# A change to a kernel

A Trainium2 kernel in raw Bass. Each change is traced through the code before it is run; then its result is given, and at the end why.

## The inputs

The reference program's inputs, by name, type and shape:

~~~text
x: float32 [8, 128, 128]
ctx_768: float32 [8, 128, 96]
mask_BxS_bf1: bool [8, 128]
mask_BxS2_bf1: bool [8, 128]
mask_BxS2_bk0: bool [8, 128]
L0_attn_Wq: float32 [128, 1024]
L0_attn_Wk: float32 [128, 1024]
L0_attn_Wv: float32 [128, 1024]
L0_attn_Wo: float32 [1024, 128]
L0_xattn_Wq: float32 [128, 512]
L0_xattn_Wk: float32 [96, 512]
L0_xattn_Wv: float32 [96, 512]
L0_xattn_Wout: float32 [512, 128]
L0_xattn_bout: float32 [128]
L0_ffn_router_w: float32 [8, 128]
L0_ffn_w1: float32 [8, 128, 512]
L0_ffn_b1: float32 [8, 512]
L0_ffn_w2: float32 [8, 512, 128]
L0_ffn_b2: float32 [8, 128]
L1_attn_Wq: float32 [16, 128, 64]
L1_attn_Wk: float32 [16, 128, 64]
L1_attn_Wv: float32 [16, 128, 64]
L1_attn_proj_w: float32 [128, 1024]
L1_attn_proj_b: float32 [128]
L1_xattn_Wq: float32 [128, 128]
L1_xattn_Wk: float32 [96, 128]
L1_xattn_Wv: float32 [96, 128]
L1_xattn_W_film_in: float32 [128, 256]
L1_xattn_b_film_in: float32 [256]
L1_xattn_W_film_out: float32 [128, 256]
L1_xattn_b_film_out: float32 [256]
L1_xattn_g_norm_in: float32 [128]
L1_xattn_b_norm_in: float32 [128]
L1_xattn_g_norm_out: float32 [128]
L1_xattn_b_norm_out: float32 [128]
L1_xattn_g_ffn: float32 [128]
L1_xattn_b_ffn: float32 [128]
L1_xattn_W1: float32 [128, 512]
L1_xattn_b1: float32 [512]
L1_xattn_W2: float32 [512, 128]
L1_xattn_b2: float32 [128]
L1_xattn_log_dt: float32 [128]
L1_xattn_A_re: float32 [128, 64]
L1_xattn_A_im: float32 [128, 64]
L1_xattn_C_re: float32 [128, 64]
L1_xattn_C_im: float32 [128, 64]
L1_xattn_D_skip: float32 [128]
L1_xattn_mod_gate: float32 []
L1_ffn_wqkv: float32 [2, 128, 1536]
L1_ffn_q_scale: float32 [2, 64]
L1_ffn_k_scale: float32 [2, 64]
L1_ffn_wo: float32 [2, 512, 128]
L1_ffn_ln_g: float32 [2, 128]
L1_ffn_ln_b: float32 [2, 128]
L1_ffn_w1: float32 [2, 128, 682]
L1_ffn_b1: float32 [2, 682]
L1_ffn_w2: float32 [2, 341, 128]
L1_ffn_b2: float32 [2, 128]
L2_attn_Wq: float32 [128, 128]
L2_attn_bq: float32 [128]
L2_attn_Wk: float32 [128, 128]
L2_attn_bk: float32 [128]
L2_attn_Wv: float32 [128, 128]
L2_attn_bv: float32 [128]
L2_attn_Wo: float32 [128, 128]
L2_attn_bo: float32 [128]
L2_attn_rel_k_emb: float32 [257, 8]
L2_attn_rel_v_emb: float32 [257, 8]
L2_xattn_Wq: float32 [128, 128]
L2_xattn_Wk: float32 [96, 128]
L2_xattn_Wv: float32 [96, 128]
L2_xattn_Wo: float32 [128, 128]
L2_ffn_gate_w: float32 [128, 8]
L2_ffn_w1: float32 [8, 128, 512]
L2_ffn_w2: float32 [8, 512, 128]
L3_attn_Wq_down: float32 [128, 1024]
L3_attn_Wk_down: float32 [128, 1024]
L3_attn_Wv_down: float32 [128, 1024]
L3_attn_Wq_up_c: float32 [64, 4]
L3_attn_Wq_up_e: float32 [64, 4]
L3_attn_Wk_up_c: float32 [64, 4]
L3_attn_Wk_up_e: float32 [64, 4]
L3_attn_Wv_up: float32 [64, 8]
L3_attn_Wc: float32 [128, 128]
L3_xattn_ln_x_g: float32 [96]
L3_xattn_ln_x_b: float32 [96]
L3_xattn_ln_l_g: float32 [128]
L3_xattn_ln_l_b: float32 [128]
L3_xattn_qn_g: float32 [64]
L3_xattn_kn_g: float32 [64]
L3_xattn_Wq: float32 [128, 128]
L3_xattn_Wkv: float32 [256, 96]
L3_xattn_Wlkv: float32 [256, 128]
L3_xattn_Wo: float32 [128, 128]
L3_xattn_bo: float32 [128]
L3_ffn_w_g: float32 [128, 8]
L3_ffn_c_fc: float32 [8, 128, 512]
L3_ffn_c_proj: float32 [8, 512, 128]
~~~

## The kernel

This version passes the check below. Parts that the changes do not touch are left out, as marked.

~~~python
# ... lines 1 to 3 stand in the diff
from concourse import mybir
LAYERS = (0, 1, 2, 3, 4, 5, 6, 7, 8, 9, 10, 11)
ALU = mybir.AluOpType
ACT = mybir.ActivationFunctionType
F32 = mybir.dt.float32
BF16 = mybir.dt.bfloat16
AX_X = mybir.AxisListType.X
ds = bass.ds
P = 128
B = 8
PAIRS = B // 2
D = 128
CTX = 96
BANK = 512
BIG = 3.0e38
FAR = 2.0 ** 100
class Marks:
    def __init__(self, sem, names, base=0):
        self.sem, self.names, self.now, self.base = sem, list(names), 0, base
        self.last_turn, self.left_out = None, []
        assert len(set(self.names)) == len(self.names)
    def leave_out(self, turn, names):
        self.last_turn, self.left_out = turn, [n for n in names if n in self.names]
    def turn(self):
        return len(self.names)
    def credit(self, eng, upto=None):
        until = len(self.names) if upto is None else self.names.index(upto)
        if until > self.now:
            if self.now:
                eng.wait_ge(self.sem, self.now)
            eng.sem_inc(self.sem, until - self.now)
        self.now = until
    def mark(self, name):
        while self.now >= 2 * len(self.names) and self.names[self.now % len(self.names)] in self.left_out:
            self.now += 1
        assert self.names[self.now % len(self.names)] == name, (self.names[self.now % len(self.names)], name)
        self.now += 1
        return 1
    def at(self, name, it=0):
        place = self.names.index(name)
        if isinstance(it, int) and it == self.last_turn:
            place -= sum(n in self.left_out for n in self.names[:place])
        return (it + 1) * len(self.names) + (self.base + place + 1)
class Core:
# ... lines 48 to 55 left out
    def marks(self, name, names):
        return Marks(self.sem(name), names)
    def count(self, name):
        if name not in self.counts:
            self.counts[name] = Count(self.sem(name))
        self.counts[name].base = self.counts[name].raised
        return self.counts[name]
    def loop_marks(self, name, names, loops):
        count = self.count(name)
# ... lines 65 to 74 left out
        self.tensor, self.at = tensor, 0
# ... lines 76 to 85 left out
def layernorm_all(core, tag, src=None, out=None, outT=None, gain=None, bias=None, width=D,
                  turn=True):
    nc = core.nc
    src = core.x if src is None else src
# ... lines 90 to 93 left out
    V = core.ln_marks("dve", ["half"] + stats(0) + stats(1) + [f"xn{b}" for b in range(B)]
                      + (["out1"] if turn else []))
    G = core.ln_marks("pool", ["rstd0", "rstd1"])
    T = core.ln_marks("pe", [f"t{b}" for b in range(B)] if turn else [])
    A = core.ln_marks("act", ["out0"] if turn else [])
# ... lines 99 to 102 left out
            nc.vector.memset(ve[:, B:], -0.5).then_inc(V.sem, V.mark("half"))
# ... lines 104 to 127 left out
        def _(pool):
            for n, half in enumerate(HALVES):
                pool.wait_ge(V.sem, V.at(f"eps{n}", -1))
                rows = slice(half[0], half[-1] + 1)
                nc.gpsimd.tensor_tensor(rstd[:, rows], ve[:, rows], ve[:, B:B + len(half)], ALU.pow) \
                    .then_inc(G.sem, G.mark(f"rstd{n}"))
        @block.tensor
        def _(pe):
            for b in range(B if turn else 0):
                pe.wait_ge(V.sem, V.at(f"xn{b}", -1))
                nc.tensor.transpose(core.ps[b // 4][0:width, (b % 4) * P:(b % 4 + 1) * P], out[:, b, 0:width],
                                    core.ident[:, :]).then_inc(T.sem, T.mark(f"t{b}"))
# ... lines 140 to 143 left out
            act.wait_ge(T.sem, T.at("t3", -1))
# ... lines 145 to 151 left out
    def __init__(self, core, c, groups, keys, V, A, G, T, banks_s, banks_t, mask=None):
        self.core, self.nc, self.groups, self.keys = core, core.nc, groups, keys
        self.V, self.A, self.G, self.T = V, A, G, T
        self.banks_s, self.banks_t, self.mask = banks_s, banks_t, mask
        self.ahead = len(banks_s)
        self.hd = BANK // keys
        self.prob = c.take(self.ahead, BANK)
        self.probT = c.take(2, BANK)
        self.masked = c.take(self.ahead, BANK) if mask is not None else None
        self.top = c.take(self.ahead, self.hd)
        self.total = c.take(self.ahead, self.hd)
        self.inv = c.take(self.ahead, self.hd)
# ... lines 164 to 170 left out
            pe.wait_ge(self.V.sem, self.before(self.V, "mask", g - self.ahead, it))
        else:
            pe.wait_ge(self.A.sem, self.before(self.A, "exp", g - self.ahead, it))
        bank = self.core.ps[self.banks_s[u]]
# ... lines 175 to 177 left out
    def pe_scores_read(self, pe, it):
        m, name = (self.V, "mask") if self.mask is not None else (self.A, "exp")
        pe.wait_ge(m.sem, m.at(f"{name}{len(self.groups) - 1}", it))
# ... lines 181 to 183 left out
        src = self.core.ps[self.banks_s[u]][:, :]
# ... lines 185 to 198 left out
        src = self.masked[:, u, :] if self.mask is not None else self.core.ps[self.banks_s[u]][:, :]
# ... lines 200 to 204 left out
    def dve_recip(self, dve, it, g):
        u = g % self.ahead
        dve.wait_ge(self.A.sem, self.A.at(f"exp{g}", it))
        dve.wait_ge(self.G.sem, self.before(self.G, "norm", g - self.ahead, it))
        self.nc.vector.reciprocal(self.inv[:, u, :], self.total[:, u, :]) \
            .then_inc(self.V.sem, self.V.mark(f"inv{g}"))
# ... lines 211 to 216 left out
    def pe_turn(self, pe, it, g):
        pe.wait_ge(self.G.sem, self.G.at(f"norm{g}", it))
        pe.wait_ge(self.V.sem, self.before(self.V, "pT", g - 2, it))
        bank = self.core.ps[self.banks_t[g % 2]]
        for j in range(BANK // P):
            mm = self.nc.tensor.transpose(bank[:, j * P:(j + 1) * P], self.prob[:, g % self.ahead, j * P:(j + 1) * P],
                                          self.core.ident[:, :])
        mm.then_inc(self.T.sem, self.T.mark(f"t{g}"))
    def dve_copy(self, dve, it, g):
        u = g % 2
        dve.wait_ge(self.T.sem, self.T.at(f"t{g}", it))
        dve.wait_ge(self.T.sem, self.before(self.T, "o", g - 2, it))
        self.nc.vector.tensor_copy(self.probT[:, u, :], self.core.ps[self.banks_t[u]][:, :]) \
            .then_inc(self.V.sem, self.V.mark(f"pT{g}"))
# ... lines 231 to 250 left out
    def run_pe(self, pe, it, before_turns=None, before_values=None):
# ... lines 252 to 279 left out
    def run_pool(self, pool, it):
        for g in range(len(self.groups)):
            self.pool_norm(pool, it, g)
def for_heads(bias, n=4):
    return bias.unsqueeze(1).broadcast_to([bias.shape[0], n, bias.shape[1]])
def names_of(groups, masked, ahead):
    probe = Softmax.__new__(Softmax)
    probe.groups, probe.mask, probe.ahead = [None] * groups, (True if masked else None), ahead
    return probe.names()
def attention_by_pairs(core, tag, c, names, heads, make, wq, wk, wv, wo, src, rows, scale,
                       bq=None, bk=None, bv=None, bo=None, key_bias=None):
    nc, ps = core.nc, core.ps
    CH = 4
    Q_BANKS, K_BANKS, V_BANKS, Y_BANKS = (4, 5), (6, 7), (0, 1), (2, 3)
    qT, kT, v = c.take(CH, 2 * P), c.take(CH, 2 * P), c.take(2, BANK)
    src2, oT = c.take(2 * P), c.take(2, BANK)
# ... lines 296 to 300 left out
    V = core.marks(f"{tag}_dve", vs + ["q0", "q1", "v1", "x0", "x1"])
    A = core.marks(f"{tag}_act", as_ + ["k0", "k1", "oT0", "oT1", "v0"])
    G = core.marks(f"{tag}_pool", gs + ["src"] + (["bias"] if key_bias is not None else []))
    T = core.marks(f"{tag}_pe", ts[:cut] + ["q0", "q1", "k0", "k1"] + ts[cut:] + ["v0", "v1", "y0", "y1"])
    for m in (V, A, G, T):
        m.leave_out(PAIRS - 1, ["q0", "q1", "k0", "k1", "v0", "v1", "src", "bias"])
    sm = make(heads(qT, kT, v), V, A, G, T, pair_bias)
    def pair(a, it):
        return a[:, ds(it * (2 * P) + 2 * P, 2 * P)]
    def turns(eng, turn):
        with eng.Fori(0, PAIRS - 1) as it:
            turn(it, True)
        turn(PAIRS - 1, False)
    with nc.Block(tag, no_gpsimd_drain=True) as block:
# ... lines 315 to 318 left out
                    pool.wait_ge(T.sem, T.at("v1", it - 1))
                nc.gpsimd.tensor_copy(src2[:rows, :], pair(src[:rows], it)).then_inc(G.sem, G.mark("src"))
# ... lines 321 to 324 left out
                        .then_inc(G.sem, G.mark("bias"))
            def turn(it, more):
                sm.run_pool(pool, it)
                if more:
                    next_pair(it)
# ... lines 330 to 343 left out
                pe.wait_ge(G.sem, G.at("src", it))
# ... lines 345 to 353 left out
                    pe.wait_ge(A.sem, A.at("v0", it - 1))
                    pe.wait_ge(V.sem, V.at("v1", it - 1))
# ... lines 356 to 361 left out
                pe.wait_ge(V.sem, V.at("q1", it - 1))
                pe.wait_ge(A.sem, A.at("k1", it - 1))
# ... lines 364 to 383 left out
        def _(act):
            def keys_out(it):
                for half in range(2):
# ... lines 387 to 390 left out
                    else:
                        for i in range(2):
                            a = nc.scalar.activation(kT[:, 2 * half + i, :],
                                                     ps[K_BANKS[half]][:, i * 2 * P:(i + 1) * 2 * P], ACT.Identity,
                                                     bias=bk[:, 2 * half + i:2 * half + i + 1])
                    a.then_inc(A.sem, A.mark(f"k{half}"))
            def values_out(it):
                act.wait_ge(T.sem, T.at("v0", it))
                nc.scalar.copy(v[:, 0, :], ps[V_BANKS[0]][:, :]).then_inc(A.sem, A.mark("v0"))
# ... lines 400 to 416 left out
        def _(dve):
# ... lines 418 to 430 left out
                dve.wait_ge(T.sem, T.at("v1", it))
                nc.vector.tensor_copy(v[:, 1, :], ps[V_BANKS[1]][:, :]).then_inc(V.sem, V.mark("v1"))
            def turn(it, more):
                if key_bias is not None:
                    dve.wait_ge(G.sem, G.at("bias", it - 1))
# ... lines 436 to 439 left out
                for u in range(2):
                    dve.wait_ge(T.sem, T.at(f"y{u}", it))
                    xr = core.x[:, ds(it * 2 + u, 1), :].rearrange("p a d -> p (a d)")
# ... lines 443 to 449 left out
def layer_l0_xattn(core, tag, w):
    ps = core.ps
    H, K = 8, 64
    CH = H * K // P
    c = Carve(core.scratch)
    wq, wk, wv = w.take(H * K), w.take(H * K), w.take(H * K)
    wo, bo = w.take(CH, D), w.take(D)
    def heads(qT, kT, v):
        groups = []
        for u in range(2):
            for par in range(2):
                rows, tok = slice(K * par, K * par + K), slice(u * P, u * P + P)
# ... lines 462 to 471 left out
def small_groups(qT, kT, v, ps, o_banks):
    groups = []
    for u in range(2):
        for j in range(4):
            part, tok = slice(32 * j, 32 * j + 8), slice(u * P, u * P + P)
            groups.append(dict(
                q=[qT[part, i, tok] for i in range(4)], k=[kT[part, i, tok] for i in range(4)],
                v=[v[:, u, (4 * i + j) * 32:(4 * i + j + 1) * 32] for i in range(4)],
                o=[ps[o_banks[u]][32 * j:32 * j + 32, i * P:(i + 1) * P] for i in range(4)]))
    return groups
# ... lines 482 to 492 stand in the diff
        self.core, self.nc = core, core.nc
        self.src, self.out = core.x if src is None else src, core.xn if out is None else out
        self.halves = 0 if earlier is None else earlier.halves + 2
        counts = [core.count(f"norm_{n}") for n in self.EVENTS] if earlier is None else earlier.counts
        self.counts = counts
        self.stats, self.aggr, self.eps, self.rstd, self.xn, self.turned = counts
    def batch(self, count, b):
        return count.at(self.halves * (B // 2) + b)
    def half(self, count, h):
        return count.at(self.halves + h)
    def dve_stats(self, dve, h):
        nc, core, half = self.nc, self.core, B // 2
        st, mv, ve = core.ln_st, core.ln_mv, core.ln_ve
        for b in range(half * h, half * h + half):
            nc.vector.bn_stats(st[:, b, :], self.src[:, b, :]).then_inc(self.stats.sem, self.stats.up())
# ... lines 508 to 514 left out
        core, half = self.core, B // 2
# ... lines 516 to 520 left out
    def dve(self, dve):
        for h in range(2):
            self.dve_stats(dve, h)
        for h in range(2):
            self.dve_xn(dve, h)
    def pool(self, pool, h):
        core, half = self.core, B // 2
        pool.wait_ge(self.eps.sem, self.half(self.eps, h))
        rows = slice(half * h, half * h + half)
        self.nc.gpsimd.tensor_tensor(core.ln_rstd[:, rows], core.ln_ve[:, rows], core.ln_half[:, rows], ALU.pow) \
            .then_inc(self.rstd.sem, self.rstd.up())
    def pe(self, pe, h, bank):
        for b in range(B // 2 * h, B // 2 * (h + 1)):
            pe.wait_ge(self.xn.sem, self.batch(self.xn, b))
            t = self.nc.tensor.transpose(self.core.ps[bank][:, b % 4 * P:(b % 4 + 1) * P], self.out[:, b, :],
                                         self.core.ident[:, :])
        t.then_inc(self.turned.sem, self.turned.up())
class SmallHeads:
    STEPS = 2 * B
    EVENTS = ("scores", "tops", "shifted", "turned", "exped", "valued", "outs", "back", "inverse", "normed",
              "turned_out", "outT", "projected", "added")
    def __init__(self, core, c, wo, more=None, o=None):
        self.core, self.nc, self.wo = core, core.nc, wo
# ... lines 544 to 546 left out
        self.qT, self.km = c.take(B * P), c.take(4, B * P)
        self.vaug = c.take(B * 16, 9).rearrange("p (b h) d -> p b h d", h=16)
        self.shift, self.top = c.take(4, BANK), c.take(4, 4)
        self.prob = self.take_prob(c)
        m = more if more is not None else c
        self.oT, self.inv, self.o2 = m.take(BANK), m.take(2, 16), m.take(2, P)
# ... lines 553 to 561 left out
    def by_head(self, ap):
        return ap.rearrange("p (h k) -> p h k", h=4)
# ... lines 564 to 567 left out
    def pe_products(self, pe, p, start, stop):
        b = p // 2
        for n in (2 * p, 2 * p + 1):
            rows = slice(32 * (n % 4), 32 * (n % 4) + 32)
# ... lines 572 to 575 left out
    def pe_masks(self, pe, p, bias):
        for n in (2 * p, 2 * p + 1):
            on, mask = bias(p // 2, n % 4)
# ... lines 579 to 670 left out
    def act_exp(self, act, p, scale):
        for n in (2 * p, 2 * p + 1):
            act.wait_ge(self.turned.sem, self.turned.at(n))
            self.nc.scalar.activation(self.prob_of(n), self.by_head(self.core.ps[4 + n % 2][:, :]), ACT.Exp, scale=scale) \
                .then_inc(self.exped.sem, self.exped.up())
# ... lines 676 to 690 left out
    nc, ps, norm = core.nc, core.ps, NormInBlock(core)
    c = Carve(core.scratch)
    wq, wk, wv, wo, of_four = w.take(P), w.take(P), w.take(P), w.take(D), w.take(4)
    sm = SmallHeads(core, c, wo)
    keys = c.take(BANK)
    ones_set, keys_made, values_made, keys_out, keys_read, keys_out1, values_out, x_out, queries_made, queries_out = (
        core.count(n) for n in ("ones_set", "keys_made", "values_made", "keys_out", "keys_read",
                                                "keys_out1", "values_out", "x_out", "queries_made", "queries_out"))
    half = lambda h: slice(h * BANK, h * BANK + BANK)
# ... lines 700 to 770 left out
    nc, ps, norm = core.nc, core.ps, NormInBlock(core)
# ... lines 772 to 775 left out
    sm = SmallHeads(core, c, wc)
# ... lines 777 to 779 left out
    (ones_set, eff_made, eff_out, x_out, made, rotated, k_summed, q_summed, keys_out, values_made, values_out) = (
        core.count(n) for n in ("ones_set", "eff_made", "eff_out", "x_out", "made", "rotated",
                                                "k_summed", "q_summed", "keys_out", "values_made", "values_out"))
    half = lambda h: slice(h * BANK, h * BANK + BANK)
# ... lines 784 to 878 left out
        self.eng, self.chain, self.n = eng, chain, 0
# ... lines 880 to 886 left out
def mixture(core, tag, c, w1, w2, act_func, gates, b1=None, aside=None):
    nc, ps, x = core.nc, core.ps, core.x
# ... lines 889 to 893 left out
    V = core.loop_marks("mixture_dve", ["gate"] + [f"acc{n}" for n in range(U)], E // 2)
    A = core.loop_marks("mixture_act", (["bias"] if b1 is not None else []) + [f"h{n}" for n in range(U * HC)], E // 2)
    T = core.loop_marks("mixture_pe", [m for n in range(U) for m in [f"u{n * HC + i}" for i in range(HC)]
                                 + ([f"y{n - 1}"] if n else [])] + [f"y{U - 1}"], E // 2)
# ... lines 898 to 900 left out
        def _(sp):
            with sp.Fori(0, E // 2) as it:
                for s in range(2):
                    sp.wait_ge(T.sem, T.at(f"y{2 * s + 1}", it - 1))
                    sp.dma_start(wa[s], w1[ds(it * 2 + s, 1)].rearrange("e p f -> p (e f)")).then_inc(loads[s].sem, 16)
                    sp.dma_start(wb[s].rearrange("p c d -> p (c d)"),
                                 w2[ds(it * 2 + s, 1)].rearrange("e p f -> p (e f)")).then_inc(loads[s].sem, 16)
        @block.gpsimd
        def _(pool):
            if aside is not None:
                aside(pool)
# ... lines 912 to 1016 left out
        def _(pe):
            pe_logits(core, pe, tag, wr, logits_done)
        @block.scalar
        def _(act):
            act.wait_ge(shifted.sem, shifted.at(0))
            nc.scalar.activation(prob, prob, ACT.Exp).then_inc(exp_done.sem, exp_done.up())
# ... lines 1023 to 1057 left out
        def _(act):
            act.wait_ge(shifted.sem, shifted.at(0))
            nc.scalar.activation(prob, prob, ACT.Exp).then_inc(exp_done.sem, exp_done.up())
# ... lines 1061 to 1125 left out
        def _(act):
            act.wait_ge(shifted.sem, shifted.at(0))
            nc.scalar.activation(prob, prob, ACT.Exp).then_inc(exp_done.sem, exp_done.up())
# ... lines 1129 to 1153 left out
def layer_l0_attn(core, tag, w):
    nc, ps = core.nc, core.ps
    CH = 8
# ... lines 1157 to 1174 left out
    def bank(u, n):
        return ps[4 * u + n]
    with nc.Block(tag, no_gpsimd_drain=True) as block:
# ... lines 1178 to 1262 left out
        def _(dve):
            dve.sem_inc(V.sem, V.turn())
            dve.wait_ge(zeroed, 1)
            with dve.Fori(0, PAIRS) as it:
                for u in range(2):
                    dve.wait_ge(T.sem, T.at(f"k{u}", it))
                    for half, m in enumerate(("maxA", "maxB")):
                        nc.vector.tensor_reduce(top[:, u, 4 * half:4 * half + 4],
                                                bank(u, half)[:, :].rearrange("p (a b) -> p a b", a=4), AX_X,
                                                ALU.max, negate=True).then_inc(V.sem, V.mark(f"{m}{u}"))
                for u in range(2):
                    dve.wait_ge(A.sem, A.at(f"exp{u}", it))
                    nc.vector.reciprocal(inv[:, u, :], tot[:, u, :]).then_inc(V.sem, V.mark(f"inv{u}"))
                    dve.wait_ge(T.sem, T.at(f"t{u}", it))
                    nc.vector.tensor_copy(ekT[u][:, 0:BANK], bank(u, 2)[:, :]).then_inc(V.sem, V.mark(f"tA{u}"))
# ... lines 1278 to 1292 left out
                for u in range(2):
                    nc.vector.tensor_tensor(gg[u][:, 4:8, :], bank(u, 1)[:, :].rearrange("p (a b) -> p a b", a=4),
                                            inv[:, u, 4:8].unsqueeze(2).broadcast_to([P, 4, P]),
# ... lines 1296 to 1298 left out
                    nc.vector.tensor_copy(mm_[u], bank(u, 2)[:, 0:P]).then_inc(V.sem, V.mark(f"m{u}"))
                for u in range(2):
                    dve.wait_ge(T.sem, T.at(f"y{u}", it))
# ... lines 1302 to 1472 stand in the diff
    c = Carve(core.scratch)
    wqk, wvl = w.take(2 * P), w.take(P)
    wkc, wvc = w.take(P), w.take(P)
# ... lines 1476 to 1482 left out
    qT, kT, v = c.take(2, P), c.take(2, 2 * P), c.take(2, 2 * P)
    oT = c.take(2, P)
# ... lines 1485 to 1488 left out
    G = core.marks(f"{tag}_pool", ["copies", "root0", "root1"] + gs)
    T = core.marks(f"{tag}_pe", ["p0", "p1", "v", "tq0", "tq1"] + ts + ["y0", "y1"])
    groups = []
# ... lines 1492 to 1498 left out
    with nc.Block(f"{tag}_weights", no_gpsimd_drain=True) as block:
        @block.scalar
        def _(act):
            act.wait_ge(*core.w_loaded[tag])
        @block.vector
        def _(dve):
            dve.wait_ge(*core.w_loaded[tag])
# ... lines 1506 to 1856 left out
        def _(act):
            if outT is not None:
                act.wait_ge(s_pe.sem, s_pe.at(4))
                nc.scalar.copy(outT[:, 0:BANK], ps[1][:, :]).then_inc(s_act.sem, s_act.up())
def local_attention(core, tag, c, res, wqkv, wo, tables):
    nc, ps = core.nc, core.ps
    H, K = 8, 64
    A_BANKS, T_BANKS, QK_BANKS, O_BANKS = (0, 1), (2, 3), (4, 5), (6, 7)
# ... lines 1865 to 1904 left out
            def project(u, n):
                nc.tensor.matmul(ps[QK_BANKS[n]][:, :], core.xnT[:, u * P:(u + 1) * P],
                                 wqkv[:, n * BANK:(n + 1) * BANK], start=True, stop=True) \
                    .then_inc(qk_made.sem, qk_made.up())
# ... lines 1909 to 2078 left out
        def _(act):
            for n in range(2 * N):
                i, m = n % N, widths[n % N]
                act.wait_ge(pe_up.sem, pe_up.at(n))
                if n >= 2:
                    act.wait_ge(dve_gate.sem, dve_gate.at(n - 2))
                nc.scalar.activation(gl[0:m, n % 2, :], ps[2 * (n % 2) + 1][0:m, :], ACT.Gelu, bias=bg[0:m, i:i + 1]) \
                    .then_inc(act_gelu.sem, act_gelu.up())
# ... lines 2087 to 2098 left out
def layer_l1_ffn(core, tag, w):
    nc = core.nc
    DEPTH, HID, K = 2, 341, 64
# ... lines 2102 to 2117 left out
                def _(pe):
                    pe.wait_ge(*core.w_loaded[tag])
                @block.vector
                def _(dve):
                    dve.wait_ge(*core.w_loaded[tag])
# ... lines 2123 to 2135 left out
        def _(dve):
            nc.vector.tensor_tensor(core.x[:, :, :], core.x[:, :, :], res, ALU.add).then_inc(added, 1)
# ... lines 2138 to 2235 left out
def top_attention(core, tag, c, spare, toe, wq, wk, wv, film, film_bias, gate, g_in, b_in, u, scale_out, shift_out):
    nc, ps, norm = core.nc, core.ps, NormInBlock(core)
    H, K, TOP = 4, 32, 32
# ... lines 2239 to 2260 left out
    with nc.Block(tag, no_gpsimd_drain=True) as block:
        @block.sync
        def _(sp):
            sp.dma_start(core.conv_dram.ap(), core.conv_kp).then_inc(taps.sem, 16)
            sp.wait_ge(taps.sem, taps.base + 16)
            CHN = 16
# ... lines 2267 to 2477 left out
def state_space_out(core, tag, c, toe, u, scale_out, shift_out, w1, w2, b1, b2, gf, bf, g_out, b_out):
# ... lines 2479 to 2492 left out
    with nc.Block(tag, no_gpsimd_drain=True) as block:
# ... lines 2494 to 2563 left out
        def _(dve):
# ... lines 2565 to 2579 left out
            for h in range(2):
                dve.wait_ge(down.sem, down.at(h))
                dve.wait_ge(biased.sem, biased.at(h))
                part = u[:, in_half(h), :].rearrange("p b d -> p (b d)")
# ... lines 2584 to 2587 left out
                part = core.xn[:, in_half(h), :]
# ... lines 2589 to 2592 left out
                nc.vector.tensor_tensor(core.x[:, in_half(h), :], core.x[:, in_half(h), :], part, ALU.add) \
                    .then_inc(added.sem, added.up())
def layer_l1_xattn(core, tag, w):
    c = Carve(core.scratch)
    wq, wk, wv = w.take(P), w.take(P), w.take(P)
# ... lines 2598 to 2606 left out
def wide(*parts):
    out = []
    for a in parts:
        a = np.asarray(a)
        a = a.reshape(a.shape[0], -1)
        out.append(np.pad(a, ((0, P - a.shape[0]), (0, 0))))
    return np.ascontiguousarray(np.concatenate(out, 1))
def rows(a):
    a = np.asarray(a)
    return a.reshape(-1, P, a.shape[-1]).transpose(1, 0, 2).reshape(P, -1)
def lay_weights(i):
    g = {k: np.asarray(v) for k, v in i.items()}
    lay = {}
    lay["l0_xattn"] = wide(g["L0_xattn_Wq"], g["L0_xattn_Wk"], g["L0_xattn_Wv"],
                           rows(g["L0_xattn_Wout"]), g["L0_xattn_bout"][None])
    of_four = (np.arange(P)[:, None] % 32 // 8 == np.arange(4)[None, :]).astype(np.float32)
    lay["l2_xattn"] = wide(*[g[f"L2_xattn_W{n}"] for n in "qkvo"], of_four)
    lay["l2_ffn"] = wide(g["L2_ffn_gate_w"])
    tri = np.triu(np.ones((P, P), np.float32))
    lay["l3_ffn"] = wide(g["L3_ffn_w_g"], tri)
# ... lines 2627 to 2637 stand in the diff
                           *[g[f"L3_xattn_ln_{n}"][:, None] for n in ("x_g", "x_b", "l_g", "l_b")],
                           twice(g["L3_xattn_qn_g"]), twice(g["L3_xattn_kn_g"]))
    parts = [*xpos_tables(), np.eye(P, k=1, dtype=np.float32)]
    swapped = lambda a: np.concatenate([a[32:], a[:32]])
    every = lambda a: np.broadcast_to(a[None], (P, a.shape[0]))
# ... lines 2643 to 2680 left out
FLT_MAX = float(np.finfo(np.float32).max)
def rope_tables():
    inv = 1.0 / 10000.0 ** (np.arange(0, 4, 2, dtype=np.float32) / 4)
# ... lines 2684 to 2690 left out
def xpos_tables():
# ... lines 2692 to 2694 left out
    scale = ((half + 0.4 * 64) / (1.4 * 64))[None, :] ** ((t - P // 2) / 32.0)[:, None]
    cos, sin = np.tile(np.cos(fr), 2), np.concatenate([-np.sin(fr), np.sin(fr)], -1)
    scale = np.tile(scale, 2)
# ... lines 2698 to 2702 left out
def build(nc, x_in, ctx_in, ctxk_in, masks_in, text_in, ssm_in, out, weights, experts):
    names = [LAYER_NAMES[n] for n in LAYERS]
    with ExitStack() as ctx:
# ... lines 2706 to 2728 left out
        core.ident_bf, core.causal_bf = core.sbuf("ident_bf", [P, P], BF16), core.sbuf("causal_bf", [P, P], BF16)
        core.band_bf = core.sbuf("band_bf", [P, P], BF16)
        core.ones_bf, core.key_bias = core.sbuf("ones_bf", [P, P], BF16), core.sbuf("key_bias", [P, B * P], BF16)
        core.ps = [ctx.enter_context(nc.psum_tensor(f"bank{n}", [P, BANK], F32)) for n in range(8)]
# ... lines 2733 to 2738 stand in the diff
            name = names[n]
            width = weights[name].shape[1]
            eng.dma_start(wbuf[n % 2][:, 0:width], weights[name]).then_inc(buffer_loaded[n % 2], 16)
        with nc.Block("start", no_gpsimd_drain=True) as block:
            @block.sync
            def _(sp):
                sp.dma_start(core.ssm.inputs, ssm_in).then_inc(core.ssm.loaded, 16)
                sp.dma_start(core.x[:, :, :], x_in.rearrange("b s d -> s b d")).then_inc(loaded, 16)
                sp.dma_start(core.ctxT[:CTX, :], ctx_in).then_inc(loaded, 16)
                sp.dma_start(mask_b[:, :], masks_in.broadcast_to([P, 2 * B * P])).then_inc(loaded, 16)
                sp.dma_start(text_b[:, :], text_in).then_inc(loaded, 16)
                load_weights(sp, 0)
                sp.dma_start(core.ctxk[:, :, :], ctxk_in.rearrange("b s d -> s b d")).then_inc(loaded, 16)
                sp.wait_ge(loaded, 80)
            @block.scalar
            def _(act):
                conv_angles_act(core, act)
            @block.vector
            def _(dve):
                conv_angles_dve(core, dve)
                dve.wait_ge(loaded, 80)
# ... lines 2760 to 2765 left out
            def _(pool):
                nc.gpsimd.memset(core.ln_half[:, :], -0.5)
                nc.gpsimd.memset(core.ones_bf[:, :], 1.0)
                nc.gpsimd.memset(core.ident_bf[:, :], 0.0).then_inc(constants, 1)
                nc.gpsimd.memset(core.causal_bf[:, :], 0.0).then_inc(constants, 1)
# ... lines 2771 to 2793 left out
                    def _(sp):
                        load_weights(sp, n + 1)
# ... lines 2796 to 2801 left out
            def _(sp):
                sp.dma_start(out.rearrange("b s d -> s b d"), core.x[:, :, :]).then_inc(stored, 16)
                sp.wait_ge(stored, 16)
# ... lines 2805 to 2809 left out
def kernel(**inputs):
# ... lines 2811 to 2821 left out
    lay = lay_weights(g)
# ... lines 2823 to 2835 left out
~~~

## The check

Each version is built for the chip and then run in the instruction-level simulator with its race detector on. The run must end, and the outputs must be finite and agree with the reference within bounds. A version can fail by a data race, a semaphore race, a deadlock, NaN or inf, wrong values, a read of memory that it has not written, or a refusal by the build. The simulator fills memory that was never written with NaN and refuses most reads of bytes that still belong to an earlier tile.

## Change 1, to the kernel above

~~~diff
--- before.py
+++ after.py
@@ -1,3 +1,4 @@
+import itertools
 from contextlib import ExitStack
 import numpy as np
 import concourse.bass as bass
@@ -482,11 +483,11 @@
 class Count:
     def __init__(self, sem):
         self.sem, self.raised, self.base = sem, 0, 0
-    def up(self):
-        self.raised += 1
-        return 1
-    def at(self, n):
-        return self.base + n + 1
+    def up(self, by=1):
+        self.raised += by
+        return by
+    def at(self, n, by=1):
+        return self.base + (n + 1) * by
 class NormInBlock:
     EVENTS = ("stats", "aggr", "eps", "rstd", "xn", "turned")
     def __init__(self, core, src=None, out=None, earlier=None):
@@ -1302,171 +1303,233 @@
                     xr = core.x[:, ds(it * 2 + u, 1), :].rearrange("p a d -> p (a d)")
                     nc.vector.tensor_tensor(xr, xr, bank(u, 3)[:, 0:D], ALU.add).then_inc(V.sem, V.mark(f"x{u}"))
 def layer_l1_attn(core, tag, w):
-    nc, ps = core.nc, core.ps
-    H, K, TG = 16, 64, 8
-    SEQ = P // TG
+    nc, ps, norm = core.nc, core.ps, NormInBlock(core)
+    H, K, UNITS, STEPS = 16, 64, B // 2, 2 * B
+    S_BANKS, T_BANKS, F_BANKS, O_BANKS = (0, 1), (2, 3), (4, 5), (6, 7)
     c = Carve(core.scratch)
     wq, wk, wv = w.take(H * K), w.take(H * K), w.take(H * K)
-    wp, bp, bias = w.take(H, D), w.take(D), w.take(P)
-    q, k, vT = (c.take(SEQ, H, TG)[0:K] for _ in range(3))
-    v = c.take(SEQ, K)
-    oT = c.take(H, P)[0:K]
-    groups = [dict(q=[q[:, 4 * g + i].rearrange("p a b -> p (a b)") for i in range(4)],
-                   k=[k[:, 4 * g + i].rearrange("p a b -> p (a b)") for i in range(4)],
-                   v=[v[:, 4 * g + i, :] for i in range(4)],
-                   o=[ps[2 + g % 2][0:K, i * P:(i + 1) * P] for i in range(4)]) for g in range(4)]
-    CHUNKS = [(n, half) for half in range(2) for n in "qkv"]
-    dsts, wts = dict(q=q, k=k, v=vT), dict(q=wq, k=wk, v=wv)
-    S_BANKS, T_BANKS, O_BANKS, Y_BANK = (6, 7, 4, 5), (0, 1), (2, 3), 2
-    V = core.marks(f"{tag}_dve", [f"{n}{g}" for g in range(4) for n in ("mask", "max")]
-                   + ["inv0", "inv1", "pT0", "inv2", "pT1", "odd_q0", "inv3", "pT2", "odd_k0", "pT3",
-                      "odd_v0", "odd_q1", "odd_k1", "odd_v1", "x"])
-    A = core.marks(f"{tag}_act", ["exp0", "v0", "exp1", "v1", "exp2", "exp3", "even_q0", "even_k0", "oT0", "even_v0",
-                                  "oT1", "even_q1", "even_k1", "even_v1", "oT2", "oT3"])
-    G = core.marks(f"{tag}_pool", [f"norm{g}" for g in range(4)])
-    T = core.marks(f"{tag}_pe", ["s0", "s1", "s2", "s3", "vt0", "vt1", "q0", "k0", "v0", "q1", "t0", "t1", "o0", "t2",
-                                 "o1", "k1", "t3", "o2", "v1", "o3", "y"])
-    T.leave_out(B - 1, [f"{n}{half}" for n, half in CHUNKS])
-    for m, part in ((V, "odd"), (A, "even")):
-        m.leave_out(B - 1, [f"{part}_{n}{half}" for n, half in CHUNKS])
-    sm = Softmax(core, c, groups, P, V, A, G, T, S_BANKS, T_BANKS, mask=lambda g: for_heads(bias))
-    layernorm_all(core, tag)
-    def halves(dst, half, par):
-        return dst[:, :, 8 * half + par:8 * half + 8:2, :].rearrange("p s c t -> p c s t")
-    def source(m, par):
-        return ps[S_BANKS[m % 4]][64 * par:64 * par + 64, :].rearrange("p (c s t) -> p c s t", c=4, t=TG)
-    def turns(eng, turn):
-        with eng.Fori(0, B - 1) as it:
-            turn(it, True)
-        turn(B - 1, False)
+    wp, bp = w.take(H, D), w.take(1)
+    qT, kT = (c.take(2 * 16, P).rearrange("p (r s) t -> p r s t", r=2) for _ in range(2))
+    vtok = c.take(2, H * K)
+    vaug = c.take(4 * 16, K + 1).rearrange("p (r s) d -> p r s d", r=4)
+    shift, prob = c.take(2, BANK), c.take(8, P)
+    top, inv = c.take(2, 4), c.take(2, 4)
+    o, oT = c.take(2 * 4, P).rearrange("p (r j) d -> p r j d", r=2), c.take(H, P)
+    yT, y = c.take(2, P), c.take(2, D)
+    by_head = lambda ap: ap.rearrange("p (h k) -> p h k", k=P)
+    tokens = lambda ap: ap.rearrange("p (b t) -> p b t", b=2)
+    rows = lambda n: slice(K * n, K * n + K)
+    half = lambda h: slice(h * BANK, h * BANK + BANK)
+    (ones_set, x_out, filled, emptied, stored, loaded0, loaded1, scores, tops, shifted, turned, exped, valued, inverse,
+     normed, added) = (
+        core.count(n) for n in (
+            "ones_set", "x_out", "bank_filled", "bank_emptied", "v_stored", "v_loaded0", "v_loaded1",
+            "attn_scores", "attn_tops", "attn_shifted", "attn_turned", "attn_exped", "attn_valued", "attn_inverse",
+            "attn_normed", "attn_added"))
+    loaded = (loaded0, loaded1)
+    TURNS = range(-5, STEPS + 2)
+    PER_TURN = 3
+    def projections(n):
+        return [((n + 5) // 4, PER_TURN * ((n + 5) % 4) + j) for j in range(PER_TURN)] if n + 5 < 4 * UNITS else []
+    def finished(n):
+        return (n - 5) // 4 if n >= 5 and n % 4 == 1 else None
+    order = []
+    for n in TURNS:
+        order += [] if finished(n) is None else [("yT", finished(n), i) for i in range(2)]
+        order += [("in", u, m) for u, m in projections(n)] + ([("o", n - 1)] if 0 <= n - 1 < STEPS else [])
+        order += [] if finished(n) is None else [("y", finished(n))]
+    place = {name: f for f, name in enumerate(order)}
     with nc.Block(tag, no_gpsimd_drain=True) as block:
+        @block.sync
+        def _(sp):
+            for b in range(B):
+                sp.wait_ge(emptied.sem, emptied.at(place["in", b // 2, b % 2 * 2 + 1]))
+                if b >= 2:
+                    sp.wait_ge(loaded[b % 2].sem, loaded[b % 2].at(b // 2 - 1, 16))
+                sp.dma_start(core.v_dram.ap()[b % 2], vtok[:, b % 2, :]).then_inc(stored.sem, stored.up(16))
+                sp.wait_ge(stored.sem, stored.at(b, 16))
+                if b == 0:
+                    sp.wait_ge(ones_set.sem, ones_set.at(0))
+                if b >= 4:
+                    sp.wait_ge(valued.sem, valued.at(4 * (b - 4) + 3))
+                src = bass.AP(tensor=core.v_dram.ap().tensor, offset=b % 2 * P * H * K,
+                              ap=[[K, P], [8 * H * K, 16], [1, K]])
+                sp.dma_start(vaug[:, b % 4, :, 0:K], src).then_inc(loaded[b % 2].sem, loaded[b % 2].up(16))
         @block.gpsimd
         def _(pool):
-            G.credit(pool)
-            turns(pool, lambda it, more: sm.run_pool(pool, it))
+            nc.gpsimd.memset(vaug[:, :, :, K:K + 1], 1.0).then_inc(ones_set.sem, ones_set.up())
+            for h in range(2):
+                norm.pool(pool, h)
+            for u in range(UNITS):
+                pool.wait_ge(emptied.sem, emptied.at(place["y", u]))
+                xs = core.x[:, 2 * u:2 * u + 2, :]
+                nc.gpsimd.tensor_tensor(xs, xs, y, ALU.add).then_inc(added.sem, added.up())
+            pool.wait_ge(added.sem, added.at(UNITS - 1))
         @block.tensor
         def _(pe):
-            def project(it, m):
-                n, half = CHUNKS[m]
-                if m >= 4:
-                    pe.wait_ge(V.sem, V.at("odd_{}{}".format(*CHUNKS[m - 4]), it))
-                for i in range(4):
-                    ch = 4 * half + i
-                    mm = nc.tensor.matmul(ps[S_BANKS[m % 4]][:, i * P:(i + 1) * P], wts[n][:, ch * P:(ch + 1) * P],
-                                          core.xnT[:, ds(it * P + P, P)], start=True, stop=True)
-                mm.then_inc(T.sem, T.mark(f"{n}{half}"))
-            def turn(it, more):
-                pe.wait_ge(V.sem, V.at("odd_v1", it - 1))
-                pe.wait_ge(A.sem, A.at("even_v1", it - 1))
-                for g in range(4):
-                    sm.pe_scores(pe, it, g)
-                for half in range(2):
-                    for s in range(8):
-                        mm = nc.tensor.transpose(ps[T_BANKS[half]][:, s * K:(s + 1) * K],
-                                                 vT[:, 8 * half + s].rearrange("p a b -> p (a b)"),
-                                                 core.ident[0:K, 0:K])
-                    mm.then_inc(T.sem, T.mark(f"vt{half}"))
-                if more:
-                    sm.pe_scores_read(pe, it)
-                    for m in range(4):
-                        project(it, m)
-                pe.wait_ge(A.sem, A.at("v1", it))
-                sm.pe_turn(pe, it, 0)
-                sm.pe_turn(pe, it, 1)
-                pe.wait_ge(V.sem, V.at("x", it - 1))
-                sm.pe_values(pe, it, 0)
-                sm.pe_turn(pe, it, 2)
-                sm.pe_values(pe, it, 1)
-                if more:
-                    project(it, 4)
-                sm.pe_turn(pe, it, 3)
-                pe.wait_ge(A.sem, A.at("oT0", it))
-                sm.pe_values(pe, it, 2)
-                if more:
-                    project(it, 5)
-                pe.wait_ge(A.sem, A.at("oT1", it))
-                sm.pe_values(pe, it, 3)
-                pe.wait_ge(A.sem, A.at("oT3", it))
-                for h in range(H):
-                    nc.tensor.matmul(ps[Y_BANK][:, 0:D], oT[:, h, :], wp[0:K, h, :], start=(h == 0), stop=False)
-                nc.tensor.matmul(ps[Y_BANK][:, 0:D], core.ones[0:1, 0:P], bp[0:1, :], start=False, stop=True) \
-                    .then_inc(T.sem, T.mark("y"))
+            fills = itertools.count()
+            def bank():
+                f = next(fills)
+                if f >= 2:
+                    pe.wait_ge(emptied.sem, emptied.at(f - 2))
+                return ps[F_BANKS[f % 2]]
+            def project(u, m):
+                out = bank()
+                if m < 4:
+                    b = 2 * u + m // 2
+                    t = nc.tensor.matmul(out[:, :], core.xnT[:, b * P:(b + 1) * P], wv[:, m % 2 * BANK:m % 2 * BANK + BANK],
+                                         start=True, stop=True)
+                else:
+                    weight, first = (wq, 4 * (m - 4)) if m < 8 else (wk, 4 * (m - 8))
+                    for i in range(4):
+                        for n in range(2):
+                            t = nc.tensor.matmul(
+                                tokens(out[rows(n), i * P:(i + 1) * P]), weight[:, (first + i) * K:(first + i + 1) * K],
+                                tokens(core.xnT[:, 2 * u * P:2 * u * P + 2 * P])[:, :, rows(n)], start=True, stop=True)
+                t.then_inc(filled.sem, filled.up())
             pe.wait_ge(*core.w_loaded[tag])
-            for m, (n, half) in enumerate(CHUNKS):
-                T.credit(pe, f"{n}{half}")
-                project(-1, m)
-            T.credit(pe)
-            turns(pe, turn)
+            norm.pe(pe, 0, O_BANKS[0])
+            pe.wait_ge(x_out.sem, x_out.at(0))
+            for n in TURNS:
+                if 0 <= n < STEPS:
+                    for i in range(2):
+                        pe.wait_ge(shifted.sem, shifted.at(2 * n + i))
+                        if n > 0:
+                            pe.wait_ge(exped.sem, exped.at(2 * (n - 1) + i))
+                        for j in range(4):
+                            t = nc.tensor.transpose(ps[T_BANKS[i]][:, j * P:(j + 1) * P],
+                                                    shift[:, i, j * P:(j + 1) * P], core.ident[:, :])
+                        t.then_inc(turned.sem, turned.up())
+                if 0 <= n + 1 < STEPS:
+                    u, first = (n + 1) // 4, (n + 1) % 4 * 4
+                    if first == 0:
+                        pe.wait_ge(emptied.sem, emptied.at(place["in", u, 11]))
+                    for i in range(2):
+                        nc.tensor.matmul(by_head(ps[S_BANKS[i]][:, :]), core.ident_bf[:, :],
+                                         for_heads(core.causal_bf[:, :]), start=True, stop=False)
+                    for j in range(4):
+                        for i in range(2):
+                            t = nc.tensor.matmul(ps[S_BANKS[i]][:, j * P:(j + 1) * P], qT[rows(i), u % 2, first + j, :],
+                                                 kT[rows(i), u % 2, first + j, :], start=False, stop=(j == 3))
+                            if j == 3:
+                                t.then_inc(scores.sem, scores.up())
+                if finished(n) is not None:
+                    pe.wait_ge(emptied.sem, emptied.at(place["o", 4 * finished(n) + 3]))
+                    outs = [bank(), bank()]
+                    for h in range(H):
+                        for i in range(2):
+                            t = nc.tensor.matmul(outs[i][:, 0:P], wp[rows(i), h, :], oT[rows(i), h, :],
+                                                 start=(h == 0), stop=(h == H - 1))
+                            if h == H - 1:
+                                t.then_inc(filled.sem, filled.up())
+                for u, m in projections(n):
+                    if u == 2 and m == 0:
+                        pe.wait_ge(x_out.sem, x_out.at(1))
+                    project(u, m)
+                if n == -5:
+                    norm.pe(pe, 1, O_BANKS[1])
+                if 0 <= n < STEPS:
+                    b = n // 2
+                    if n == 0:
+                        pe.wait_ge(x_out.sem, x_out.at(1))
+                    if n % 2 == 0:
+                        pe.wait_ge(loaded[b % 2].sem, loaded[b % 2].at(b // 2, 16))
+                    for i in range(2):
+                        if n > 0:
+                            pe.wait_ge(normed.sem, normed.at(2 * (n - 1) + i))
+                        pe.wait_ge(exped.sem, exped.at(2 * n + i))
+                        for j in range(4):
+                            t = nc.tensor.matmul(ps[O_BANKS[i]][:, j * (K + 1):(j + 1) * (K + 1)], prob[:, 4 * i + j, :],
+                                                 vaug[:, b % 4, 8 * i + n % 2 * 4 + j, :], start=True, stop=True)
+                        t.then_inc(valued.sem, valued.up())
+                if 0 <= n - 1 < STEPS:
+                    pe.wait_ge(normed.sem, normed.at(2 * (n - 1) + 1))
+                    out = bank()
+                    for j in range(4):
+                        t = nc.tensor.transpose(out[:, j * P:(j + 1) * P], o[:, (n - 1) % 2, j, :], core.ident[:, :])
+                    t.then_inc(filled.sem, filled.up())
+                if finished(n) is not None:
+                    pe.wait_ge(emptied.sem, emptied.at(place["yT", finished(n), 1]))
+                    out = bank()
+                    for i in range(2):
+                        t = nc.tensor.transpose(out[:, i * P:(i + 1) * P], yT[:, i, :], core.ident[:, :])
+                    t.then_inc(filled.sem, filled.up())
         @block.scalar
         def _(act):
-            def even(it, m):
-                n, half = CHUNKS[m]
-                act.wait_ge(T.sem, T.at(f"{n}{half}", it))
-                nc.scalar.mul(halves(dsts[n], half, 0), source(m, 0), K ** -0.5 if n == "q" else 1.0) \
-                    .then_inc(A.sem, A.mark(f"even_{n}{half}"))
-            def out(it, g):
-                act.wait_ge(T.sem, T.at(f"o{g}", it))
-                nc.scalar.copy(oT.rearrange("p h (s t) -> p s h t", t=TG)[:, 4 * g:4 * g + 4],
-                               ps[O_BANKS[g % 2]][0:K, :].rearrange("p (s h t) -> p s h t", s=4, t=TG)) \
-                    .then_inc(A.sem, A.mark(f"oT{g}"))
-            def turn(it, more):
-                for g in range(4):
-                    sm.act_exp(act, it, g)
-                    if g < 2:
-                        act.wait_ge(T.sem, T.at(f"vt{g}", it))
-                        nc.scalar.copy(v[:, 8 * g:8 * g + 8, :].rearrange("p a b -> p (a b)"),
-                                       ps[T_BANKS[g]][:, :]).then_inc(A.sem, A.mark(f"v{g}"))
-                if more:
-                    even(it, 0)
-                    even(it, 1)
-                out(it, 0)
-                if more:
-                    even(it, 2)
-                out(it, 1)
-                if more:
-                    for m in (3, 4, 5):
-                        even(it, m)
-                out(it, 2)
-                out(it, 3)
-            for m, (n, half) in enumerate(CHUNKS):
-                A.credit(act, f"even_{n}{half}")
-                even(-1, m)
-            A.credit(act)
+            fills = itertools.count()
+            def bank():
+                f = next(fills)
+                act.wait_ge(filled.sem, filled.at(f))
+                return ps[F_BANKS[f % 2]]
+            def empty(u, m):
+                src = bank()
+                if m < 4:
+                    b = 2 * u + m // 2
+                    if b >= 2 and m % 2 == 0:
+                        act.wait_ge(stored.sem, stored.at(b - 2, 16))
+                    a = nc.scalar.copy(vtok[:, b % 2, m % 2 * BANK:m % 2 * BANK + BANK], src[:, :])
+                else:
+                    dst, first, scale = (qT, 4 * (m - 4), K ** -0.5) if m < 8 else (kT, 4 * (m - 8), 1.0)
+                    a = nc.scalar.mul(
+                        dst[:, u % 2, :, :].rearrange("p s (t i) -> p s t i", i=H)[:, :, :, first:first + 4],
+                        src[:, :].rearrange("p (i s t) -> p s t i", i=4, t=8), scale)
+                a.then_inc(emptied.sem, emptied.up())
             core.load_table(ACT.Exp)
-            turns(act, turn)
+            act.wait_ge(*core.w_loaded[tag])
+            act.wait_ge(norm.turned.sem, norm.half(norm.turned, 0))
+            nc.scalar.copy(core.xnT[:, half(0)], ps[O_BANKS[0]][:, :]).then_inc(x_out.sem, x_out.up())
+            for n in TURNS:
+                if 0 <= n < STEPS:
+                    for i in range(2):
+                        act.wait_ge(turned.sem, turned.at(2 * n + i))
+                        nc.scalar.activation(prob[:, 4 * i:4 * i + 4, :], by_head(ps[T_BANKS[i]][:, :]), ACT.Exp) \
+                            .then_inc(exped.sem, exped.up())
+                if finished(n) is not None:
+                    for i in range(2):
+                        nc.scalar.activation(yT[:, :, rows(i)], tokens(bank()[:, 0:P]), ACT.Identity, bias=bp) \
+                            .then_inc(emptied.sem, emptied.up())
+                for u, m in projections(n):
+                    empty(u, m)
+                if 0 <= n - 1 < STEPS:
+                    at = ((n - 1) // 2 % 2 * 8 + (n - 1) % 2 * 4) * 8
+                    nc.scalar.copy(oT[:, :, at:at + 32].rearrange("p i (j t) -> p i j t", t=8),
+                                   bank()[:, :].rearrange("p (j t i) -> p i j t", j=4, t=8)) \
+                        .then_inc(emptied.sem, emptied.up())
+                if finished(n) is not None:
+                    src = bank()
+                    if finished(n) > 0:
+                        act.wait_ge(added.sem, added.at(finished(n) - 1))
+                    nc.scalar.copy(y.rearrange("p b d -> p (b d)"), src[:, 0:2 * D]).then_inc(emptied.sem, emptied.up())
         @block.vector
         def _(dve):
-            def odd(it, m):
-                n, half = CHUNKS[m]
-                dve.wait_ge(A.sem, A.at(f"even_{n}{half}", it))
-                nc.vector.tensor_scalar(halves(dsts[n], half, 1), source(m, 1), K ** -0.5 if n == "q" else 1.0, None,
-                                        ALU.mult).then_inc(V.sem, V.mark(f"odd_{n}{half}"))
-            def turn(it, more):
-                for g in range(4):
-                    sm.dve_max(dve, it, g)
-                sm.dve_recip(dve, it, 0)
-                sm.dve_recip(dve, it, 1)
-                sm.dve_copy(dve, it, 0)
-                sm.dve_recip(dve, it, 2)
-                sm.dve_copy(dve, it, 1)
-                if more:
-                    odd(it, 0)
-                sm.dve_recip(dve, it, 3)
-                sm.dve_copy(dve, it, 2)
-                if more:
-                    odd(it, 1)
-                sm.dve_copy(dve, it, 3)
-                if more:
-                    for m in (2, 3, 4, 5):
-                        odd(it, m)
-                dve.wait_ge(T.sem, T.at("y", it))
-                xr = core.x[:, ds(it, 1), :].rearrange("p a d -> p (a d)")
-                nc.vector.tensor_tensor(xr, xr, ps[Y_BANK][:, 0:D], ALU.add).then_inc(V.sem, V.mark("x"))
-            for m, (n, half) in enumerate(CHUNKS):
-                V.credit(dve, f"odd_{n}{half}")
-                odd(-1, m)
-            V.credit(dve)
-            turns(dve, turn)
+            norm.dve(dve)
+            dve.wait_ge(norm.turned.sem, norm.half(norm.turned, 1))
+            dve.wait_ge(x_out.sem, x_out.at(0))
+            nc.vector.tensor_copy(core.xnT[:, half(1)], ps[O_BANKS[1]][:, :]).then_inc(x_out.sem, x_out.up())
+            for n in range(-1, STEPS):
+                if n + 1 < STEPS:
+                    for i in range(2):
+                        dve.wait_ge(scores.sem, scores.at(2 * (n + 1) + i))
+                        nc.vector.tensor_reduce(top[:, i, :], by_head(ps[S_BANKS[i]][:, :]), AX_X, ALU.max, negate=True) \
+                            .then_inc(tops.sem, tops.up())
+                    for i in range(2):
+                        dve.wait_ge(tops.sem, tops.at(2 * (n + 1) + i))
+                        nc.vector.tensor_tensor(by_head(shift[:, i, :]), by_head(ps[S_BANKS[i]][:, :]),
+                                                top[:, i, :].unsqueeze(2).broadcast_to([P, 4, P]), ALU.add) \
+                            .then_inc(shifted.sem, shifted.up())
+                if n >= 0:
+                    for i in range(2):
+                        dve.wait_ge(valued.sem, valued.at(2 * n + i))
+                        out = ps[O_BANKS[i]][:, 0:4 * (K + 1)].rearrange("p (h k) -> p h k", k=K + 1)
+                        nc.vector.reciprocal(inv[:, i, :], out[:, :, K]).then_inc(inverse.sem, inverse.up())
+                    if n >= 2:
+                        dve.wait_ge(filled.sem, filled.at(place["o", n - 2]))
+                    for i in range(2):
+                        dve.wait_ge(inverse.sem, inverse.at(2 * n + i))
+                        out = ps[O_BANKS[i]][:, 0:4 * (K + 1)].rearrange("p (h k) -> p h k", k=K + 1)
+                        nc.vector.tensor_tensor(o[:, n % 2, :, rows(i)], out[:, :, 0:K],
+                                                inv[:, i, :].unsqueeze(2).broadcast_to([P, 4, K]), ALU.mult) \
+                            .then_inc(normed.sem, normed.up())
 def layer_l3_xattn(core, tag, w):
     nc, ps = core.nc, core.ps
     H, K = 2, 64
@@ -2627,11 +2690,9 @@
     lay["l0_ffn"] = wide(g["L0_ffn_router_w"].T, g["L0_ffn_b1"].reshape(8, 4, P).transpose(2, 0, 1), g["L0_ffn_b2"])
     lay["l0_attn"] = wide(g["L0_attn_Wq"], g["L0_attn_Wk"], rows(g["L0_attn_Wv"].T), rows(g["L0_attn_Wo"]))
     heads = lambda a: a.transpose(1, 0, 2).reshape(D, 16 * 64)
-    pos = np.arange(P) % 8 * 16 + np.arange(P) // 8
-    interleaved = np.where(pos[:, None] >= pos[None, :], 0.0, -FLT_MAX).astype(np.float32)
-    lay["l1_attn"] = wide(*[heads(g[f"L1_attn_W{n}"]) for n in "qkv"],
-                          g["L1_attn_proj_w"].T.reshape(16, 64, D).transpose(1, 0, 2),
-                          g["L1_attn_proj_b"][None], interleaved)
+    proj = g["L1_attn_proj_w"].T.reshape(16, 64, D).transpose(1, 0, 2)
+    lay["l1_attn"] = wide(*[heads(g[f"L1_attn_W{n}"]) for n in "qkv"], np.concatenate([proj, proj]),
+                          g["L1_attn_proj_b"][:, None])
     twice = lambda a: np.concatenate([a, a])[:, None]
     lkv = g["L3_xattn_Wlkv"].T
     lay["l3_xattn"] = wide(g["L3_xattn_Wq"].T, lkv, g["L3_xattn_Wkv"].T, g["L3_xattn_Wo"].T, g["L3_xattn_bo"][None],
@@ -2733,6 +2794,7 @@
         buffer_loaded = [core.sem(f"weights{n}_loaded") for n in range(2)]
         core.w_loaded = {name: (buffer_loaded[n % 2], 16 * (n // 2 + 1)) for n, name in enumerate(names)}
         core.conv_dram = nc.dram_tensor("conv_kernels", (P, 2 * P), F32, kind="Internal")
+        core.v_dram = nc.dram_tensor("values", (2, P, 16 * 64), F32, kind="Internal")
         loaded, prepared, stored = core.sem("inputs_loaded"), core.sem("constants_ready"), core.sem("out_stored")
         constants = core.sem("bf_constants_cleared")
         def load_weights(eng, n):
~~~

### Trace

1. The diff in order. (a) `import itertools`. (b) `Count.up(by)` and `Count.at(n, by)` gain a step argument. (c) `layer_l1_attn` is rewritten: fill banks 4 and 5, score banks 0 and 1, turn banks 2 and 3, output banks 6 and 7; buffers `qT`, `kT`, `vtok`, `vaug`, `shift`, `prob`, `o`, `oT`, `yT`, `y`; counts `filled`, `emptied`, `stored`, `loaded0/1` and others; V goes through DRAM on the sync queue. (d) `lay_weights` doubles `proj` over 128 partitions and lays the bias as a column. (e) `core.v_dram` (2, 128, 1024) is added.

2. Count arithmetic. `up()` adds 1 and `at(n)` is base+n+1, as before. For DMA, `up(16)` and `at(n,16)` = base+16(n+1). `core.count` resets base to `raised`, so bases hold if each block raises exactly what it counts. Closed.

3. Order of fills. Units 4, STEPS 16, TURNS -5..17. `projections(n)` is non-empty for n+5 < 16, so n = -5..10, three each, 48 in all. `finished(n)`: n=5,9,13,17 give 0..3. Order per turn: yT pair, in, o(n-1), y. PE per turn: turns, scores, finished pair `outs`, projections, values, o(n-1), y. ACT: exp, yT pair, empties, o, y. All three agree. The PE `outs = [bank(), bank()]` waits for both f-2 and f-1 releases before filling; ACT has emptied all earlier ones without needing PE's later work. Closed.

4. Weights. Width: 3·1024 + 16·128 + 1 = 5121 columns; the old one was 3072+2048+128+128 = 5376. `w.take(H, D)` gives [P,16,128]; `wide` reshapes `np.concatenate([proj, proj])` to (128, 2048). Bias is `[:, None]`, (128,1), matching `w.take(1)`. Smaller than before. The float scratch: qT 4096, kT 4096, vtok 2048, vaug 64·65=4160, shift 1024, prob 1024, top and inv 16, o 1024, oT 2048, yT 256, y 256 = 20048 words, 80192 bytes. Old: q,k,vT 3·2048, v 1024, oT 2048, plus softmax prob 2048, probT 1024, masked 2048 and small = about 14.4K words, 57 KB. The scratch capacity lies in left-out lines. Growth is about 22 KB, so whether `Carve` admits it cannot be formed here.

5. Head and sequence layout. `qT[rows(n), u%2, s, :]`: unit u has two batches, 16 groups of 8 tokens each. PE projects head first+i into rows(n), with `tokens(xnT[256 columns])[:, :, rows(n)]`, which is [P, 2, 64]: for both batches, tokens 64n..64n+63. Output `tokens(out[rows(n), i*P:(i+1)*P])` is [64, 2, 64]. ACT reads `(i s t)` with i=4, t=8, so s=16: s 0..7 are batch 0, s 8..15 batch 1. Hence slot s on rows(n) is group 8n + s%8 of batch s//8. The destination is column t·16+head. Source order p s t i and destination `[:, :, :, first:first+4]` both are [P,16,8,4]. Closed.

6. Scores. Step n: b = n//2, slots first+j with first = n%4·4. Slots 0..3 and 4..7 are batch 2u, 8..15 batch 2u+1. Step n takes groups 8i + n%2·4 + j of batch n//2. `vaug[:, b%4, 8*i + n%2*4 + j, :]` matches. The V partition order must be t·16+head. The DRAM row for token is 1024 long: element token·1024+head·64+d. The AP: partition step K=64, count 128: p·64 = t·1024+head·64 with p=16t+head; group step 8·1024; inner 64. Exact match. Range: 127·64+15·8192+63 = 131071, inside one slot of 131072. Closed.

7. The causal mask: old interleaved order put token t·16.. as `pos = P%8*16 + P//8`, so position = t·16+head with mask pos >= pos', which is plain causal on the new order. `causal_bf` is built in left-out lines; the old mask used 0 and -FLT_MAX with row query ≥ column key. Used as a moving operand against `ident_bf` stationary, it gives causal_bf itself. Its other use and orientation are not printed; `for_heads` of a [P,128] gives [P,4,128]. If it holds a value like -FLT_MAX in bf16 it rounds to a large finite or infinite number; that line is left out.

8. Accumulation. Bank S_i: one start=True matmul covers all 512 columns, then four start=False matmuls add at 128 columns each. The bits are set over all columns, so each adds. `stop=(j == 3)` only on the last; the Trainium skill's PSUM page says `last_mm` has no observable effect. The q/k contraction on rows(0) and rows(1) goes to different banks 0 and 1. The same page warns only of different row tiles in one bank. For the yT matmuls, outs[0] from rows 0, outs[1] from rows 64: different banks. Here the identity matmul (full rows) then a row tile into the same bank: does a full K=128 matmul followed by a 64-row one collide? The Tensor page states that matmuls complete in program order, and the full tile shares rows with both halves, so no concurrency arises. Projection writes use full K and column tiles 0 and 64, partitions disjoint. In these, `start=True` per column block clears bits in its bank and quadrant, yet nothing accumulates later. Closed.

9. Scores banks: who releases them? At turn n PE first waits `shifted.at(2n+i)` for both i, then writes scores n+1. `shifted` n is DVE's last read of S banks for n. Closed. `shift` buffer: DVE rewrites it for n+1 after `tops` n+1, which needs scores n+1, which PE issues after transposes n. Does that order transposes n's reads before the DVE write? Scores matmuls complete after the transposes, in program order. Closed. `top[:, i]` is rewritten by reduce n+1 while the adds of n read it: scores n+1 follow `shifted` n. Closed.

10. T banks: transposes n wait `exped(2(n-1)+i)`. `prob`: ACT exp n writes after `turned(2n+i)`; values n-1 read prob and precede transposes n on PE. Closed. O banks: values n wait `normed(2(n-1)+i)`; n=0 waits x_out both. `inv`: reciprocal n waits valued(2n+i), issued after PE passed `normed(2(n-1)+i)`. Closed. `o[:, n%2]`: DVE waits `filled` of o(n-2), PE's transpose. Closed.

11. `qT` reuse. Unit u+2 empties slots read by scores of unit u. Unit 2 projections occur at n = 3..6; scores for unit 0 are steps 0..3, issued at turns -1..2, before the fills of turn 3. ACT waits `filled`, later than those. Unit 2's q/k start at m=4, n=4. Closed. Scores for unit 1, step 4, at turn 3: needs `emptied` of ("in",1,11), issued at turn n=-5+4+3=2. Closed.

12. `oT`. Column `at` = ((n-1)//2%2·8+(n-1)%2·4)·8, so token 8·group within 64 on rows by i: o columns rows(i) transpose to partitions 64i. Steps 4f..4f+3 fill 128 columns. PE at finished turn 4f+5 waits `o` 4f+3 (turn 4f+4). The next write is o(4f+4), filled at that same turn after `outs`, and ACT waits it. Output columns: batch·64 + token%64, `tokens(...)` [128,2,64] into yT[:, :, rows(i)]. Then transposed to tokens. yT rewrite is four turns later, after the `yT` transpose. `y` waits `added`. Closed.

13. V path. b: `emptied` at m=2·(b%2)+1; sp stores, waits, loads after `valued(4(b-4)+3)`, both i of step 2(b-4)+1. `stored` guards vtok reuse by b-2 on ACT at m%2==0. DRAM slot reuse waits loaded b-2. Deadlock test: b=4 load waits valued(3), step 1; ACT's vtok wait for b=6 (u=3, turn 7) needs stored(4): sp must have passed load b=3, needing nothing late. b=7: stored(5), after load 4, valued(3). Closed. b=5 store waits loaded(3). Load 0 is needed at PE turn 0: emptied (0,1) at turn -5. Closed.

14. LN start. `norm.pe` half 0 writes bank 6, ACT copies; half 1 writes bank 7 after turn -5, DVE copies. Units 0 and 1 need half 0 only; unit 2, m 0 waits x_out.at(1). `x_out` increments come from ACT and DVE, but DVE waits at(0) first. `loaded0/1` are separate. `core.x` is updated by pool while LN reads it: y(0) comes after x_out through PE waits. `vtok` at the first block use: the previous layer ends in a Block. The bank 6 and 7 accesses at turn 0 are after both. `bp` is read by ACT after `w_loaded`. `core.ones` is no longer needed for the bias. Engine ends: pool waits its last `added`; a DVE reading `core.x` next is past the block.

15. Weighing. The riskiest accesses are the DRAM round trip of V, closed by `stored.at(b, 16)`, and the reuse of `shift`, closed by PE order. What remains is the unseen capacity of `core.scratch` and the unseen content of `causal_bf`; the latter exists already for other layers' score masks. No printed line breaks, so the forecast is a pass.

Verdict before the run: it passes the check (chance of passing: 77 in 100).

### Result

The version passed the check. It also gave the right result on a Trainium2 chip.

## Why change 1 passed

A near version failed with a data race:

~~~text
RaceCondition: Single-core race (core 0)
READ(x_res) without proper synchronization with prior op WRITE(x_res) which is Pool instruction #233, but this READ is only synchronized with Pool instructions through #232.
Prior Instruction I-2371 :  PL TensorTensor wait:S[bank_emptied]>=76 out=[dt.float32@x_res_set+768:[[1024, 128], [1, 256]]] in=[dt.float32@x_res_set+768:[[1024, 128], [1, 256]], dt.float32@scratch_set+19792:[[25088, 128], [1, 256]]] op=AluOpType.add  update:S[attn_added]++1
Current Instruction I-4631 : DVE BNStats out=[dt.float32@ln_st_set+36:[[48, 128], [1, 6]]] in=[dt.float32@x_res_set+768:[[1024, 128], [1, 128]]]  update:S[norm_stats]++1
~~~

From that version to this one:

~~~diff
--- before.py
+++ after.py
@@ -1365,4 +1365,5 @@
                 xs = core.x[:, 2 * u:2 * u + 2, :]
                 nc.gpsimd.tensor_tensor(xs, xs, y, ALU.add).then_inc(added.sem, added.up())
+            pool.wait_ge(added.sem, added.at(UNITS - 1))
         @block.tensor
         def _(pe):
~~~

The easiest break is the last Pool add into `core.x`. ACT's `added.at(finished(n) - 1)` covers the adds of units 0, 1 and 2 only; nothing inside the compute of this block needs the add of unit 3. The Block is opened with `no_gpsimd_drain=True`. The Trainium skill's PSUM page says that a sequencer waits only for prior instructions to be dispatched, so passing the end of a block opened with `no_gpsimd_drain=True` does not by itself show that the add has finished. `pool.wait_ge(added.sem, added.at(UNITS - 1))` makes Pool wait for the increment attached to the add, which fires on completion.

The near version lacks only that line. Its message names the Pool add waiting for `bank_emptied` 76: 48 projection fills, 16 `o` fills and 12 `yT`/`y` fills are 76, so this is `("y", 3)`. Its offset 768 is batch 6 times 128. The DVE `BNStats` that follows reads 128 columns at the same offset and is ordered with Pool only through #232, while the add is #233. The reader is likely the next norm's `bn_stats(st[:, b, :], self.src[:, b, :])`. The rule comes from the message together with that page. The passing version ran on the chip; the near version's chip behaviour is not run.

The trace in hindsight. The forecast was right. Step 14 decided it: "pool waits its last `added`". Step 15 nevertheless named the V round trip and `shift` as riskiest, not this add.

Step 8 is false in "The same page warns only of different row tiles in one bank": the PSUM page also warns of different engines on one bank and quadrant, and of two open groups there. Neither breaks the scores.

Step 14 closes `vtok` with "the previous layer ends in a Block", which the near message shows is not enough for Pool work when the Block is opened with `no_gpsimd_drain=True`; the earlier block's lines are left out.

Steps 4 and 7 rested on left-out lines. The result settles both: the message gives `scratch_set` rows of 25088 words against 20048 taken, with `y` at 19792 as the sums give, and the outputs agreed with `causal_bf`.

To carry over. When a rewrite moves the last update of a persistent buffer to Pool in a block opened with `no_gpsimd_drain=True`, check that something waits for the completion of the final update, not only of those that later iterations reuse.
